# A change to a kernel

A Trainium2 kernel in raw Bass. Each change is traced through the code before it is run; then its result is given, and at the end why.

## The inputs

From the reference program:

~~~python
kernel_name = 'mk_vit_tower_d1_tok_img768_r4_8bcfc3'
~~~

The reference program's inputs, by name, type and shape:

~~~text
x: float32 [64, 3, 224, 224]
L0_tok_W: float32 [768, 192]
L0_tok_b: float32 [192]
L0_tok_pos_table: float32 [197, 192]
L0_tok_class_token: float32 [1, 1, 192]
L0_attn_w_qkv: float32 [576, 192]
L0_attn_b_qkv: float32 [576]
L0_attn_w_proj: float32 [192, 192]
L0_attn_b_proj: float32 [192]
L0_ffn_w1: float32 [192, 96]
L0_ffn_b1: float32 [96]
L0_ffn_w2: float32 [96, 8]
L0_ffn_b2: float32 [8]
L0_ffn_down_w: float32 [8, 192, 256]
L0_ffn_down_b: float32 [8, 256]
L0_ffn_up_w: float32 [8, 256, 192]
L0_ffn_gamma: float32 [192]
L0_ffn_beta: float32 [192]
~~~

## The kernel

This version passes the check below. Parts that the changes do not touch are left out, as marked.

~~~python
from contextlib import ExitStack
import numpy as np
import concourse.bass as bass
from concourse import mybir
F32 = mybir.dt.float32
BF16 = mybir.dt.bfloat16
F16 = mybir.dt.float16
I32 = mybir.dt.int32
U32 = mybir.dt.uint32
ALU = mybir.AluOpType
ACT = mybir.ActivationFunctionType
AXL = mybir.AxisListType
RMAX = bass.bass_isa.ReduceOp.max
B, C_IMG, HW, PATCH = 64, 3, 224, 16
D = 192
SIDE = HW // PATCH
SEQ = SIDE * SIDE + 1
TOK = B * SEQ
HEADS, HD = 12, 16
SLOT = 32
GRP = 3
PB = 16
NG = SIDE // 2
ROWS = 2 * B
# ... lines 25 to 31 left out
D1 = D - 128
KB = D1 + 3
# ... lines 34 to 43 left out
NTILES = 108
NOWHERE = 1 << 24
R = 6
# ... lines 47 to 55 left out
STAMP = 69
# ... lines 57 to 59 left out
VP = 2 * HEADS * SLOT
VW = 2 * VP + 2 * D
def need(eng, sem, value):
    if isinstance(value, int) and value <= 0:
        return
    eng.wait_ge(sem, value)
def need_apart(eng, sem, value, tick):
    need(eng, sem, value)
    if not isinstance(value, int):
        eng.sem_inc(tick, 1)
# ... lines 70 to 118 left out
def turn_maxima(nc, p, bank, values, n, sem):
    nc.tensor.transpose(bank[0:n, 0:128], values, p.idf[:]).then_inc(sem, 1)
# ... lines 121 to 125 left out
def make_link(eng, sem, start=0):
    count = [start]
    def link(ins):
        count[0] += 1
        ins.then_inc(sem, 1)
        eng.wait_ge(sem, count[0])
    return link
class Program:
    def __init__(self, nc, ctx, ins, out):
# ... lines 135 to 138 left out
        sb = self.sb
        self.hD = nc.dram_tensor("h_rows", (B, SEQ, D), F32, kind="Internal").ap()
        self.h2D = nc.dram_tensor("h2_rows", (B, SEQ, D), F32, kind="Internal").ap()
        self.qD = nc.dram_tensor("q_ints", (COUPLES, 128, 2 * GRP, SEQ), BF16, kind="Internal").ap()
        self.kD = nc.dram_tensor("k_ints", (COUPLES, 128, 2 * GRP, SEQ), BF16, kind="Internal").ap()
        self.vD = nc.dram_tensor("v_ints", (COUPLES, 128, VW), BF16, kind="Internal").ap()
        self.idf = sb("ident_f32", [128, 128], f)
        self.idb = sb("ident_bf16", [128, 128], BF16)
        self.sc = sb("scalars", [128, 48], f)
        self.wp0 = sb("w_proj_q0", [128, D], BF16)
        self.wp1 = sb("w_proj_q1", [KB, D], BF16)
# ... lines 150 to 155 left out
    def sb(self, name, shape, dt, ctx=None):
        return (ctx or self.ctx).enter_context(self.nc.sbuf_tensor(name, shape, dt))
    def ps(self, name, shape, dt, ctx):
        return ctx.enter_context(self.nc.psum_tensor(name, shape, dt))
    def sems(self, ctx, prefix, names):
        sems = [ctx.enter_context(self.nc.semaphore(f"{prefix}_{n}")) for n in names.split()]
        if ctx is self.early:
            self.earlier += sems
        return sems
    def far(self, ctx, name, shape, dt):
        return ctx.enter_context(self.nc.sbuf_tensor(name, shape, dt, side="right"))
    def col(self, n, p0=0, p1=128):
        return self.sc[p0:p1, n:n + 1]
(C_ZMAX, C_WMAX, C_PMAX, C_SX, C_SW, C_SP, C_IX, C_IW, C_IP, C_SXW, C_QM, C_KM, C_VM, C_SQ, C_SK, C_SV,
 C_IQ, C_IK, C_IV, C_CQ, C_CK, C_CV, C_ALPHA, C_NALPHA, C_LMIN, C_SA, C_LNSA, C_IALPHA, C_SAV, C_OM, C_SO,
 C_IO, C_CO, C_SOUT, C_TMP, C_MQ, C_CQK, C_MIN, C_EPS, C_ISOUT, C_ONES, C_TOP) = range(42)
def embed(p):
    nc, I = p.nc, p.ins
    with ExitStack() as c:
# ... lines 175 to 186 left out
        (w_in, tab_in, cls_in, id_s, tab_s, cls_s, tab_out, xs_ready, tp_done, xt_ready, mm_done, h_ready, st_done, ag_done,
         g_done, h_out, cls_out) = p.sems(
            p.early, "a", "w_in tab_in cls_in id_s tab_s cls_s tab_out xs_ready tp_done xt_ready mm_done h_ready st_done ag_done "
            "g_done h_out cls_out")
        x_in = p.sems(p.early, "a", "x_in0 x_in1")
        pos_in = p.sems(p.early, "a", "pos_in0 pos_in1")
        x = I["x"].rearrange("b c (g e r) w -> g c b e (r w)", g=NG, r=PATCH)
        h_dst = p.hD[:, 1:, :].rearrange("b (g e wp) d -> g b e (wp d)", g=NG, wp=SIDE)
        with nc.Block() as block:
            @block.sync
            def _(sp):
# ... lines 198 to 200 left out
                def positions(g):
                    rows = p.posD[2 * SIDE * g:2 * SIDE * (g + 1), :].rearrange("(o e w) d -> o e (w d)", o=1, e=2)
                    sp.dma_start(posb[:, g % 2].rearrange("p w d -> p (w d)"),
                                 rows.broadcast_to([B, 2, SIDE * D])).then_inc(pos_in[g % 2], 16)
# ... lines 205 to 220 left out
            def _(act):
                pos = I["L0_tok_pos_table"]
                act.dma_start(table, pos[1:, :].rearrange("(hp wp) d -> hp wp d", hp=SIDE)).then_inc(tab_in, 16)
                act.dma_start(bias[:], I["L0_tok_b"].rearrange("(o d) -> o d", o=1).broadcast_to([2 * NG, D])).then_inc(tab_in, 16)
                act.dma_start(w_tok[:], I["L0_tok_W"].rearrange("(k f) d -> f k d", f=128)).then_inc(w_in, 16)
                act.dma_start(p.cls[:], I["L0_tok_class_token"].rearrange("a b d -> (a b) d").broadcast_to([128, D])).then_inc(cls_in, 16)
                act.dma_start(crow[:], pos[0:1, :].broadcast_to([128, D])).then_inc(cls_in, 16)
# ... lines 228 to 230 left out
                act.dma_start(p.hD[:, 0, :], p.cls[0:B, :]).then_inc(cls_out, 16)
                for t in range(NG * SIDE):
                    act.wait_ge(tp_done, t + 1)
                    need(act, mm_done, t - 1)
                    nc.scalar.copy(xt[:, t % 2, :].rearrange("p (a n) -> p a n", a=2),
                                   tp[t % 2][:, :, 0:3 * ROWS]).then_inc(xt_ready, 1)
# ... lines 237 to 239 left out
            def _(pool):
                pool.memset(p.idf[:], 0.0).then_inc(id_s, 1)
# ... lines 242 to 245 left out
                pool.tensor_copy(p.idb[:], p.idf[:]).then_inc(id_s, 1)
# ... lines 247 to 306 left out
def normalise(p):
    nc, I = p.nc, p.ins
    NT = NG * SIDE
    with ExitStack() as c:
# ... lines 311 to 314 left out
        cst = p.sb("class_stats", [128, 16], F32, c)
        w_rows = p.sb("w_rows", [128, 5, D], F32, c)
        w_tail = p.sb("w_tail", [128, 2, D], F32, c)
        wq = p.sb("w_rows_q", [128, 7, D], BF16, c)
        cw0 = p.sb("w_qkv0", [128, 3 * D], BF16, c)
        brow = p.sb("bias_row", [1, 3 * D], F32, c)
        bres = p.sb("bias_rest", [1, 3 * D], F32, c)
        bpart = p.sb("bias_parts", [1, 3, 3 * D], BF16, c)
        y = p.sb("y", [ROWS, 2, 2, D], F32, c)
        cy = p.sb("class_y", [128, D], F32, c)
        cq = p.sb("class_q", [128, D], BF16, c)
        pm = p.sb("partition_max", [128, 3], F32, c)
        mx = p.sb("qkv_max", [128, NG, 5, PAIRS], F32, c)
        pa = [p.ps(f"pa{k}", [128, 4, 128], F32, c) for k in range(2)]
# ... lines 329 to 337 stand in the diff
        CUTS = [ND * w // (SIDE // 2) for w in range(SIDE // 2 + 1)]
        def chunk(j):
            return min(128, 3 * D - j * 128)
        def columns(g):
            return (1 + 2 * SIDE * g, 2 * SIDE) if g else (0, 2 * SIDE + 1)
        x0, x1 = p.x0, p.x1
        cw1 = p.cw1
        p.cw0 = cw0
        with nc.Block() as block:
            @block.sync
            def _(sp):
                w = I["L0_attn_w_qkv"]
                sp.dma_start(w_rows[:, 0:4, :], w[0:512, :].rearrange("(t o) c -> o t c", o=128)).then_inc(ld, 16)
                sp.dma_start(w_rows[0:64, 4, :], w[512:576, :]).then_inc(ld, 16)
                sp.dma_start(w_tail[:, 0, :], I["L0_attn_w_proj"][0:128, :]).then_inc(ld, 16)
                sp.dma_start(w_tail[0:64, 1, :], I["L0_attn_w_proj"][128:192, :]).then_inc(ld, 16)
                sp.dma_start(brow[:], I["L0_attn_b_qkv"].rearrange("(o d) -> o d", o=1)).then_inc(ld, 16)
                sp.wait_ge(b_in, 1)
                for j in range(3):
                    sp.dma_start(cw1[D1 + j:D1 + j + 1, :], bpart[0:1, j, :]).then_inc(b_mv, 16)
                sp.wait_ge(b_mv, 48)
            @block.scalar
            def _(act):
                act.wait_ge(eps_ok, 1)
                act.activation(t1[:], p.mv[:, :, 1], ACT.Sqrt, bias=p.col(C_EPS, 0, ROWS)).then_inc(chain_a, 1)
                act.activation(cst[:, 10:11], cst[:, 7:8], ACT.Sqrt, bias=p.col(C_EPS)).then_inc(chain_a, 1)
                act.wait_ge(rows_ok, 1)
                for t in range(NG * SIDE // 2):
# ... lines 366 to 368 left out
                        ins = act.activation(y[:, t % 2, u, :], p.h[:, at, :], ACT.Identity, scale=rstd[:, at:at + 1],
                                             bias=t0[:, at:at + 1])
                    ins.then_inc(y_ready, 1)
            @block.gpsimd
# ... lines 373 to 384 stand in the diff
                    rows = 128 if t < 4 else 64
                    nc.tensor.transpose(pw[:, 0, t * 128:t * 128 + rows], wq[0:rows, t, 0:128], p.idb[0:rows, 0:rows])
                    nc.tensor.transpose(pw[0:D1, 1, t * 128:t * 128 + rows], wq[0:rows, t, 128:D], p.idb[0:rows, 0:rows])
                for t in range(2):
                    rows = 128 if t < 1 else 64
                    nc.tensor.transpose(pw[:, 2, t * 128:t * 128 + rows], wq[0:rows, 5 + t, 0:128], p.idb[0:rows, 0:rows])
                    last = nc.tensor.transpose(pw[0:D1, 3, t * 128:t * 128 + rows], wq[0:rows, 5 + t, 128:D],
                                               p.idb[0:rows, 0:rows])
                pe.wait_ge(cls_t, 1)
# ... lines 394 to 407 stand in the diff
                    need_apart(pe, q_max, ND * g + d - 1, tick_t)
                    first, n = columns(g)
                    for k, (q, j) in enumerate(DOUBLES[d]):
                        m = slice(j * 128, j * 128 + chunk(j))
                        o = pq[0:chunk(j), 2 * (d % 2) + k, 0:PB * n].rearrange("p (b x) -> p b x", b=PB)
                        images = slice(PB * q, PB * (q + 1))
# ... lines 414 to 422 stand in the diff
                        if t + 1 < NG * SIDE // 2:
                            turn(t + 1)
                        if g:
                            for d in range(CUTS[w2], CUTS[w2 + 1]):
# ... lines 427 to 429 left out
                pe.wait_ge(max_ok, 3)
                turn_maxima(nc, p, bank, pm[:], 3, red2)
                pe.wait_ge(max_ok, 4)
                spread_maxima(nc, p, bank, 3, red2)
            @block.vector
            def _(dve):
                link = make_link(dve, chain)
# ... lines 437 to 454 stand in the diff
                mean = p.mv[:, :, 0]
                link(dve.tensor_tensor(p.hmax[:], p.hmax[:], mean, ALU.subtract))
                link(dve.tensor_tensor(p.hmin[:], mean, p.hmin[:], ALU.subtract))
                link(dve.tensor_tensor(t0[:], p.hmax[:], p.hmin[:], ALU.max))
                link(dve.tensor_tensor(t0[:], t0[:], rstd[:], ALU.mult))
                link(dve.tensor_tensor(cst[:, 8:9], cst[:, 8:9], cst[:, 6:7], ALU.subtract))
                link(dve.tensor_tensor(cst[:, 9:10], cst[:, 6:7], cst[:, 9:10], ALU.subtract))
                link(dve.tensor_tensor(cst[:, 8:9], cst[:, 8:9], cst[:, 9:10], ALU.max))
# ... lines 463 to 468 stand in the diff
                dve.sem_inc(max_ok, 1)
                dve.wait_ge(red, 2)
                link(dve.tensor_scalar(p.sc[:, C_SX:C_SX + 3], bank[:, 128:131], 1.0 / QMAX, FLOOR, ALU.mult, ALU.max))
                link(dve.reciprocal(p.sc[:, C_IX:C_IX + 3], p.sc[:, C_SX:C_SX + 3]))
                link(dve.tensor_tensor(p.col(C_SXW), p.col(C_SX), p.col(C_SW), ALU.mult))
                link(dve.tensor_scalar(rstd[:], rstd[:], p.col(C_IX, 0, ROWS), None, ALU.mult))
                link(dve.tensor_tensor(t0[:], mean, rstd[:], ALU.mult))
                link(dve.tensor_scalar(t0[:], t0[:], -1.0, None, ALU.mult))
                dve.sem_inc(rows_ok, 1)
                link(dve.tensor_tensor(cst[:, 10:11], cst[:, 10:11], p.col(C_IX), ALU.mult))
                link(dve.tensor_scalar(cy[:], p.cls[:], cst[:, 6:7], cst[:, 10:11], ALU.subtract, ALU.mult))
                link(dve.tensor_scalar(cq[:], cy[:], MAGIC, MAGIC, ALU.add, ALU.subtract))
                dve.sem_inc(cls_t, 1)
                for src, dst, rows, s in ((w_rows[:, 0:4], wq[:, 0:4], 128, C_IW), (w_rows[0:64, 4:5], wq[0:64, 4:5], 64, C_IW),
                                          (w_tail[:, 0:1], wq[:, 5:6], 128, C_IP), (w_tail[0:64, 1:2], wq[0:64, 6:7], 64, C_IP)):
# ... lines 484 to 511 stand in the diff
                    dve.wait_ge(t_done, t + 1)
                    for dst, src, rows in ((x0, pa[b][:, 0:2, :], 128), (x1, pa[b][0:D1, 2:4, :], D1)):
                        first = 1 + 2 * SIDE * g + 4 * w2
# ... lines 515 to 520 stand in the diff
                    to = mx[0:chunk(j), g, j:j + 2, q] if j < 4 else mx[0:chunk(j), g, j, q:q + 2]
                    dve.tensor_reduce(to, pq[0:chunk(j), 2 * (d % 2):2 * (d % 2) + 2, 0:PB * columns(g)[1]],
# ... lines 523 to 529 stand in the diff
                for d in range(ND):
                    maxima(NG - 1, d)
                dve.wait_ge(q_max, ND * NG)
                link(dve.tensor_reduce(cst[:, 0:5], mx[:].rearrange("p g j q -> p j g q"), op=ALU.max, axis=AXL.XY))
                link(dve.tensor_copy(pm[:, 0:1], cst[:, 0:1]))
# ... lines 535 to 538 left out
                dve.sem_inc(max_ok, 1)
                dve.wait_ge(red2, 1)
                reduce_maxima(dve, p, bank, 3, link, C_TOP)
                dve.sem_inc(max_ok, 1)
                dve.wait_ge(red2, 2)
                s3 = p.sc[:, C_SQ:C_SQ + 3]
                link(dve.tensor_scalar(s3, bank[:, 128:131], p.col(C_SXW), 1.0 / QMAX, ALU.mult, ALU.mult))
                link(dve.tensor_scalar(s3, s3, FLOOR, None, ALU.max))
                link(dve.reciprocal(p.sc[:, C_IQ:C_IQ + 3], s3))
                link(dve.tensor_scalar(p.sc[:, C_CQ:C_CQ + 3], p.sc[:, C_IQ:C_IQ + 3], p.col(C_SXW), None, ALU.mult))
# ... lines 549 to 556 stand in the diff
                link(dve.tensor_tensor(cst[:, 15:16], cst[:, 15:16], p.col(C_CK), ALU.mult))
                link(dve.tensor_tensor(p.col(C_CQK), cst[:, 14:15], cst[:, 15:16], ALU.add))
def attend_maxima(p):
    nc = p.nc
# ... lines 561 to 572 stand in the diff
        re = p.sb("end_rows", [128, 2, 4, GRP], F32, c)
        gone = p.sb("exps_summed", [128, 2, 4, SEQ], F32, c)
        pqk = p.ps("pqk", [128, 2, 512], F32, c)
        ps = [p.ps(f"s{j}", [128, 4, 256], F32, c) for j in range(3)]
        (qk_done, y_ready, used, l_ready, x_ready, s_ready, max_done, nb_ready, exp_done, zero, masks, l_int,
         tick_p) = p.sems(
            p.early, "c", "qk_done y_ready used l_ready x_ready s_ready max_done nb_ready exp_done zero masks l_int "
            "tick_p")
        kk_in = p.sems(p.early, "c", "kk_in0 kk_in1")
        saved = p.sems(p.early, "c", "saved0 saved1")
        vsaved = p.sems(p.early, "c", "vsaved0 vsaved1")
# ... lines 584 to 590 stand in the diff
                        sp.wait_ge(used, 7 * n + 3)
                        for a in range(4):
                            lo = SLOT * a
                            sp.dma_start(kk[lo:lo + HD, s], qk[lo + HD:lo + SLOT, s]).then_inc(kk_in[s], 16)
# ... lines 595 to 597 left out
                        sp.dma_start(p.kD[bass.ds(n, 1)].rearrange("o p x t -> p (o x t)"),
                                     kk[:, s].rearrange("p g t -> p (g t)")).then_inc(saved[s], 16)
                        sp.wait_ge(used, 7 * n + 7)
                        sp.dma_start(p.vD[bass.ds(n, 1)].rearrange("o p x -> p (o x)"), vs[:, s]).then_inc(vsaved[s], 16)
                repeat(sp, COUPLES // 2, body)
                for s in range(2):
                    sp.wait_ge(saved[s], 32 * COUPLES // 2)
# ... lines 605 to 617 stand in the diff
                        need_apart(pool, s_ready, UNITS * (n - 1), tick_p)
                    need_apart(pool, y_ready, 6 * n + g + 1, tick_p)
                    pool.tensor_scalar(qk[:, s, g], y[:, g % 2], p.col(C_MQ), None, ALU.subtract).then_inc(used, 1)
                def copies(n, s):
                    need_apart(pool, qk_done, 6 * (n - 1), tick_p)
                    for x, xl, rows in ((p.x0, xl0, 128), (p.x1, xl1, KB)):
                        v = x[:, bass.ds(2 * n, 2), :]
                        to = xl[:, s].rearrange("p (k m t) -> p k m t", k=2, m=2)
                        pool.tensor_copy(to[:, 0], v[:, :, 128:192]).then_inc(x_ready, 1)
                        pool.tensor_copy(to[:, 1, :, 0:60].rearrange("p m (o t) -> p m o t", t=5),
                                         v[:, :, 192:SEQ].rearrange("p m (o t) -> p m o t", o=1).broadcast_to(
                                             [rows, 2, 12, 5])).then_inc(x_ready, 1)
                def stamps(n, s):
                    need_apart(pool, used, 7 * n + 3, tick_p)
                    for m in range(2):
                        pool.tensor_tensor(stamped(lq, s, m), ends(qk, s, m), rows_mask(rq), ALU.mult).then_inc(l_ready, 1)
# ... lines 634 to 641 left out
                def values_second(n, s):
                    need_apart(pool, y_ready, 6 * n + 5, tick_p)
                    for m in range(2):
                        half = slice(64 * m, 64 * m + 64)
                        need_apart(pool, used, 7 * n + 4 + m, tick_p)
                        for a in range(2):
                            src = y[half, 0, 0:D].rearrange("p (j w) -> p j w", w=2 * HD)[:, :, HD * a:HD * a + HD]
                            to = vs[half, s, VP + m * VP // 2:VP + (m + 1) * VP // 2]
# ... lines 650 to 702 left out
            def _(pe):
# ... lines 704 to 718 left out
                def values_second(n, s):
                    need(pe, y_ready, 6 * n + 3)
                    pe.wait_ge(x_ready, 4 * n + 4)
                    o = pqk[:, 0, 0:D]
                    nc.tensor.matmul(o, xl0[:, s, 0:128], p.wv0[:], start=True, stop=False)
                    nc.tensor.matmul(o, xl1[:, s, 0:128], p.cw1[:, 2 * D:3 * D], start=False, stop=True).then_inc(qk_done, 1)
                def values_last(n, s):
# ... lines 726 to 728 left out
                    nc.tensor.matmul(o, xl1[:, s, 128:256], p.cw1[:, 2 * D:3 * D], start=False, stop=True).then_inc(qk_done, 1)
                def scores(i, s, w):
# ... lines 731 to 741 left out
                    else:
                        for b in range(2):
                            lo = SLOT * (2 * (u % 2) + b)
                            for g in (0, 1) if u < 8 else (2,):
                                k = 2 * b + g if u < 8 else 2 * b + (u == LAST_UNIT and b == 0)
                                for m in range(2):
                                    ins = nc.tensor.matmul(o[64 * m:64 * m + 64, k, 0:SEQ],
                                                           qk[lo:lo + HD, s, g, m * SEQ + 128:m * SEQ + 192],
                                                           kk[lo:lo + HD, s, g, m * SEQ:(m + 1) * SEQ], start=True, stop=True)
                    if u == LAST_UNIT:
                        pe.wait_ge(l_ready, 2 * n + 2)
                        for g in range(GRP):
                            for m in range(2):
# ... lines 755 to 761 stand in the diff
                values_second(0, 0)
                values_last(0, 0)
                def body(i, last):
                    for s in range(2):
# ... lines 766 to 782 left out
            def _(act):
                alpha = act.alloc_register("alpha")
                act.reg_load(alpha, p.sc[0:1, C_ALPHA:C_ALPHA + 1].bitcast(I32))
                def body(i, last):
                    for s in range(2):
                        n = 2 * i + s
                        for w in range(UNITS):
# ... lines 790 to 793 left out
                            for k, to in places(u):
                                act.activation(gone[:, v % 2, k], ps[v % 3][:, k, 0:SEQ], ACT.Exp, scale=alpha,
                                               bias=nb[:, s, to:to + 1],
                                               accum_out=p.lsum[:, bass.ds(n * TILES + to, 1)]).then_inc(exp_done, 1)
                repeat(act, COUPLES // 2, body)
            @block.vector
            def _(dve):
                one = p.idf[:]
                dve.reduce_sum(rq[:], one.rearrange("p (a q) -> p a q", q=SLOT)[:, :, 0:HD], axis=AXL.X).then_inc(masks, 1)
# ... lines 803 to 812 stand in the diff
                    w = 2 * SEQ if f < GRP else 2 * D if f == GRP else D
                    dve.tensor_scalar(y[:, f % 2, 0:w], pqk[:, f % 2, 0:w], p.col(C_CQK if f < GRP else C_CV),
                                      p.col(C_MQ), ALU.mult, ALU.add).then_inc(y_ready, 1)
                def maxima(i, s, w):
# ... lines 817 to 820 left out
                    if u == LAST_UNIT:
                        dve.tensor_reduce(m[:, LASTS:TILES], o[:, 0, 0:SEQ], op=ALU.max, axis=AXL.X).then_inc(max_done, 1)
# ... lines 823 to 827 left out
                    dve.tensor_reduce(columns(m, u), src, op=ALU.max, axis=AXL.X).then_inc(max_done, 1)
# ... lines 829 to 838 left out
def attend(p):
# ... lines 840 to 842 left out
    with ExitStack() as c0:
# ... lines 844 to 849 left out
        def place_second(sp, a, m, lo, hi, sem):
            to = p.qD[lo:hi, SLOT * a + HD:SLOT * a + HD + 3, :, 128:192].rearrange("n k (g m) t -> m (k g) n t", m=2)[m]
            sp.dma_start(to, turned[72 + 9 * a:81 + 9 * a, lo:hi, 64 * m:64 * m + 64]).then_inc(sem, 16)
        def place_last(sp, a, k, m, j, sem):
            lo, hi = spans[j]
            to = p.qD[lo:hi, SLOT * a + HD + k, :, 192:SEQ].rearrange("n (g m) t -> m n g t", m=2)[m]
            rows = last_rows[j][k * (hi - lo):(k + 1) * (hi - lo), 64 * m + 15 * a:64 * m + 15 * a + 15]
            sp.dma_start(to, rows.rearrange("n (g t) -> n g t", t=5)).then_inc(sem, 16)
        with ExitStack() as c:
# ... lines 859 to 865 left out
            chain, low, red, lnd, split, turn, out_a, out_v = p.sems(p.ctx, "d", "chain low red lnd split turn out_a out_v")
            at_first = p.sems(p.ctx, "d", "at_first_sp at_first_act")
            wide = parts[:, :, 0:72].rearrange("p n (a k x) -> p n a k x", a=4, k=3)
            half = parts[:, :, 72:108].rearrange("p n (a k x) -> p n a k x", a=4, k=3)
            with nc.Block() as block:
# ... lines 871 to 883 left out
                def _(act):
# ... lines 885 to 894 left out
                    for j in (1, 3):
                        act.wait_ge(turn, 8 * j + 8 + 2)
# ... lines 897 to 899 left out
                def _(pe):
# ... lines 901 to 904 left out
                    for j, (lo, hi) in enumerate(spans):
                        pe.wait_ge(split, j + 1)
                        nc.tensor.transpose(pl[j][:], last_parts[j][:].rearrange("p k n -> p (k n)"), p.idb[:]).then_inc(turn, 1)
                        for n in range(lo, hi):
                            nc.tensor.transpose(pt[n // 8][:, n % 8, :], parts[:, n], p.idb[:]).then_inc(turn, 1)
                @block.vector
                def _(dve):
# ... lines 912 to 914 left out
                    dve.sem_inc(low, 1)
# ... lines 916 to 918 left out
                    dve.sem_inc(low, 1)
                    for j, (lo, hi) in enumerate(spans):
# ... lines 921 to 937 left out
                        dve.sem_inc(split, 1)
                        if j == 0:
                            dve.wait_ge(turn, FIRST + 1)
# ... lines 941 to 946 left out
                            dve.sem_inc(low, 1)
                            link(dve.tensor_tensor(p.col(C_SAV), p.col(C_SA), p.col(C_SV), ALU.mult))
                    dve.wait_ge(turn, FIRST + 2)
                    dve.tensor_copy(last_rows[1][:], pl[1][:]).then_inc(out_v, 1)
                    dve.wait_ge(turn, 8 + 2)
                    dve.tensor_copy(turned[:, FIRST:8], pt[0][:, FIRST:8]).then_inc(out_v, 1)
                    dve.wait_ge(turn, 24 + 2)
# ... lines 954 to 958 left out
        with ExitStack() as c:
# ... lines 960 to 968 left out
            pa = p.ps("po_images", [128, 2, 256], F32, c)
            pb = p.ps("po_rest", [128, 512], F32, c)
            (init_v, init_p, l_ready, s_ready, e_ready, p_dve, p_pool, o_done, o_out, o_abs, chain, red, placed, apart, tick_v,
             tick_p) = p.sems(
                p.ctx, "e", "init_v init_p l_ready s_ready e_ready p_dve p_pool o_done o_out o_abs chain red placed apart tick_v "
                "tick_p")
            qk_in = p.sems(p.ctx, "e", "qk_in0 qk_in1")
            v_in = p.sems(p.ctx, "e", "v_in0 v_in1")
# ... lines 977 to 990 left out
            with nc.Block() as block:
                @block.sync
                def _(sp):
                    def unfold(n):
                        sp.wait_ge(o_out, 3 * n + 3)
                        sp.dma_start(p.o1[0:D1, bass.ds((2 * n + 1) * SEQ, SEQ)],
                                     p.o1[D1:128, bass.ds(2 * n * SEQ, SEQ)]).then_inc(apart, 16)
# ... lines 998 to 1008 left out
                    sp.dma_start(p.brow[D1:KB], p.ins["L0_attn_b_proj"].rearrange("(o d) -> o d", o=1).broadcast_to([3, D])).then_inc(
# ... lines 1010 to 1012 left out
                    sp.dma_start(p.w2[:], p.ins["L0_ffn_w2"]).then_inc(p.gate_in, 16)
                    sp.dma_start(p.b1[:], p.ins["L0_ffn_b1"].rearrange("(d o) -> d o", o=1)).then_inc(p.gate_in, 16)
                    sp.dma_start(p.b2[:], p.ins["L0_ffn_b2"].rearrange("(o d) -> o d", o=1).broadcast_to([128, EXP])).then_inc(
# ... lines 1016 to 1156 left out
                def _(dve):
                    dve.reduce_sum(rk[:], p.idf[:].rearrange("p (a q) -> p a q", q=SLOT), axis=AXL.X).then_inc(init_v, 1)
# ... lines 1159 to 1172 left out
                    def peaks(n):
                        dve.wait_ge(o_out, 3 * n + 3)
                        dve.tensor_reduce(om[:, bass.ds(2 * n, 2)],
                                          p.o0[:, bass.ds(2 * n * SEQ, 2 * SEQ)].rearrange("p (m t) -> p m t", m=2), op=ALU.max,
                                          axis=AXL.X, apply_absolute_value=True).then_inc(o_abs, 1)
                        dve.tensor_reduce(om[:, bass.ds(n + B, 1)], p.o1[:, bass.ds(2 * n * SEQ, SEQ)], op=ALU.max,
                                          axis=AXL.X, apply_absolute_value=True).then_inc(o_abs, 1)
# ... lines 1180 to 1207 left out
def blocks(eng, body, slots=2):
# ... lines 1209 to 1237 left out
    def link(ins):
        count[0] += 1
        ins.then_inc(sem, 1)
        eng.wait_ge(sem, base + count[0])
# ... lines 1242 to 1244 left out
def project(p, c):
# ... lines 1246 to 1251 left out
    bpart = p.sb("b_proj_parts", [KB, 4, D], BF16, c)
# ... lines 1253 to 1261 left out
    brow, w1a, w1b, w2, b1, b2 = p.brow, p.w1a, p.w1b, p.w2, p.b1, p.b2
# ... lines 1263 to 1275 left out
    idf = p.sb("row_index_f", [128, 8], F32, c)
# ... lines 1277 to 1495 left out
        link = make_link(dve, bch)
# ... lines 1497 to 1506 left out
        link(dve.scalar_tensor_tensor(out=bpart[rows, 3], in0=bpart[rows, 1], scalar=p.idf[rows, D1 + 1:D1 + 2],
                                      in1=bpart[rows, 3], op0=ALU.mult, op1=ALU.add))
        link(dve.scalar_tensor_tensor(out=p.wp1[rows], in0=bpart[rows, 2], scalar=p.idf[rows, D1 + 2:D1 + 3],
                                      in1=bpart[rows, 3], op0=ALU.mult, op1=ALU.add))
# ... lines 1511 to 1556 left out
def plan(p, c, far):
# ... lines 1558 to 1566 left out
    done = p.far(far, "list_is_over", [1, 8, NTILES], F32)
# ... lines 1568 to 1608 left out
        link = make_link(dve, chain)
# ... lines 1610 to 1657 left out
        link = make_link(dve, gchain)
# ... lines 1659 to 1679 left out
def experts(p, c, far):
    nc = p.nc
    T = TROWS // 128
# ... lines 1683 to 1685 left out
    to = p.far(far, "row_places", [128, R, T], I32)
# ... lines 1687 to 1695 left out
    (zt, zhs, zls, dn, gs, ghs, gls, up, ys, pl, tick_p, tick_s) = p.sems(
        p.ctx, "h", "zt zhs zls dn gs ghs gls up ys pl tick_p tick_s")
    z_in = p.sems(p.ctx, "h", " ".join(f"z_in{k}" for k in range(R)))
    sent = p.sems(p.ctx, "h", " ".join(f"sent{k}" for k in range(R)))
# ... lines 1700 to 1721 left out
    def gpsimd(pool):
        def places(i, k):
            need_apart(pool, z_in[k], 16 * i + 16, tick_p)
            need_apart(pool, sent[k], 16 * T * i, tick_p)
            pool.tensor_copy(to[:, k], zin[:, k, :, D:D + 1].rearrange("p t o -> p (t o)")).then_inc(pl, 1)
# ... lines 1727 to 1837 left out
    def vector(dve):
        def rest_of_z(i, k):
# ... lines 1840 to 1843 left out
            dve.tensor_tensor(zl[:, b], pt[b][:, 0], zh[:, b, 0], ALU.subtract).then_inc(zls, 1)
            dve.tensor_tensor(zh[D1:128, b, 1], pt[b][0:D1, 1], zh[0:D1, b, 1], ALU.subtract).then_inc(zls, 1)
        def split_g(i, k):
# ... lines 1847 to 1852 left out
            dve.tensor_tensor(gl[:, k % G], g[:, b], gh[:, k % G], ALU.subtract).then_inc(gls, 1)
# ... lines 1854 to 1861 left out
def finish(p, c):
# ... lines 1863 to 1874 left out
    pw = [p.ps(f"weighted{k}", [128, 4, 256], F32, c) for k in range(2)]
# ... lines 1876 to 1882 left out
    (init, w_in, zr, first, second, wsum, rsum, sts, ags, ves, rsd, nms, ns, gb, ys, zd, tick_v, tick_t) = p.sems(
        p.ctx, "i", "init w_in zr first second wsum rsum sts ags ves rsd nms ns gb ys zd tick_v tick_t")
    h_in = p.sems(p.ctx, "i", "h_in0 h_in1 h_in2 h_in3")
    a_in = p.sems(p.ctx, "i", "a_in0 a_in1 a_in2 a_in3")
    b_in = p.sems(p.ctx, "i", "b_in0 b_in1 b_in2 b_in3")
    o_out = p.sems(p.ctx, "i", "o_out0 o_out1 o_out2 o_out3")
# ... lines 1889 to 1891 left out
    def sync(sp):
        sp.dma_start(gam[:], I["L0_ffn_gamma"].rearrange("(o d) -> o d", o=1).broadcast_to([128, D])).then_inc(w_in, 16)
        sp.dma_start(bet[:], I["L0_ffn_beta"].rearrange("(o d) -> o d", o=1).broadcast_to([128, D])).then_inc(w_in, 16)
# ... lines 1895 to 2029 left out
def build(nc, ins, out):
    with ExitStack() as ctx:
        p = Program(nc, ctx, ins, out)
        with ExitStack() as c:
# ... lines 2034 to 2040 left out
            far = lambda name, shape, dt: mid.enter_context(nc.sbuf_tensor(name, shape, dt, side="right"))
# ... lines 2042 to 2044 left out
            far = lambda name, shape, dt: after.enter_context(nc.sbuf_tensor(name, shape, dt, side="right"))
            p.x0 = far("xq_t0", [128, B, SEQ], BF16)
            p.x1 = far("xq_t1", [KB, B, SEQ], BF16)
            p.x0f = p.x0[:].rearrange("p b t -> p (b t)")
            p.x1f = p.x1[:].rearrange("p b t -> p (b t)")
            p.wslot0 = far("w_slots0", [128, GRP, 4, SLOT], BF16)
# ... lines 2051 to 2056 stand in the diff
        p.o0 = p.far(mid, "channels_t0", [128, (NBLK + 1) * BLK], F32)
        p.o1 = p.far(mid, "channels_t1", [128, (NBLK + 1) * BLK], F32)
        p.brow = p.sb("b_proj_rows", [KB, D], F32)
        p.w1a = p.sb("gate_w1a", [128, GATE], F32)
        p.w1b = p.sb("gate_w1b", [D1, GATE], F32)
        p.w2 = p.sb("gate_w2", [GATE, EXP], F32)
        p.b1 = p.sb("gate_b1", [GATE, 1], F32)
        p.b2 = p.sb("gate_b2", [128, EXP], F32)
        p.gate_in, = p.sems(p.ctx, "l", "gate_in")
# ... lines 2066 to 2078 left out
def last_stages(p, mid):
    nc = p.nc
    p.counted, p.cleared, p.tabled, p.padded, p.hi, p.lo, p.weighed = p.sems(
# ... lines 2082 to 2090 left out
    far, banks = ExitStack(), ExitStack()
# ... lines 2092 to 2149 left out
~~~

## The check

Each version is built for the chip and then run in the instruction-level simulator with its race detector on. The run must end, and the outputs must be finite and agree with the reference within bounds. A version can fail by a data race, a semaphore race, a deadlock, NaN or inf, wrong values, a read of memory that it has not written, or a refusal by the build. The simulator fills memory that was never written with NaN and refuses most reads of bytes that still belong to an earlier tile. The race detector takes semaphore waits and drains, with what follows from them, as order. Queue order serves between TensorE's matmuls and transposes, except in the row-tile case below; on another engine it does not order a compute instruction's write after an earlier compute instruction's read, whatever the distance. It also counts as data races, when nothing orders them, two engines on one PSUM bank and 32-partition quadrant, reads included; two matmuls from different row tiles of one tiling mode into one bank and quadrant; and two Pool instructions in which different Q7 cores both read or both write the same 16 partitions, the cores being counted from each operand's start partition. A wait on an engine's compute instruction covers its earlier compute instructions. Most reads of SBUF or PSUM bytes last written under another tensor's name are refused, padding included.

## Change 1, to the kernel above

~~~diff
--- before.py
+++ after.py
@@ -329,9 +329,9 @@
         pq = p.ps("pq", [128, 5, 512], F32, c)
         bank = p.ps("maxima", [128, 512], F32, c)
         (ld, chain, chain_a, red, w_t, w_ok, b_in, b_mv, y_ready, t_done, x_ready, cls_t,
-         q_done, q_max, red2, eps_ok, max_ok, rows_ok, ones_ok, tick_t) = p.sems(
+         q_done, q_max, red2, eps_ok, max_ok, rows_ok, ones_ok, cw_ok, laid, bch, tick_t) = p.sems(
             p.early, "b", "ld chain chain_a red w_t w_ok b_in b_mv y_ready t_done x_ready cls_t "
-            "q_done q_max red2 eps_ok max_ok rows_ok ones_ok tick_t")
+            "q_done q_max red2 eps_ok max_ok rows_ok ones_ok cw_ok laid bch tick_t")
         DOUBLES = ([((q, j), (q, j + 1)) for q in range(PAIRS) for j in (0, 2)]
                    + [((q, 4), (q + 1, 4)) for q in range(0, PAIRS, 2)])
         ND = len(DOUBLES)
@@ -373,12 +373,44 @@
             def _(pool):
                 pool.memset(x1[D1:KB], 1.0).then_inc(ones_ok, 1)
                 pool.wait_ge(ones_ok, 1)
+                link = make_link(pool, bch)
+                pool.wait_ge(rows_ok, 1)
+                pool.wait_ge(ld, 80)
+                link(pool.tensor_scalar(brow[:], brow[:], p.col(C_IX, 0, 1), p.col(C_IW, 0, 1), ALU.mult, ALU.mult))
+                link(pool.tensor_copy(bpart[:, 0], brow[:]))
+                link(pool.tensor_tensor(bres[:], brow[:], bpart[:, 0], ALU.subtract))
+                link(pool.tensor_copy(bpart[:, 1], bres[:]))
+                link(pool.tensor_tensor(bres[:], bres[:], bpart[:, 1], ALU.subtract))
+                link(pool.tensor_copy(bpart[:, 2], bres[:]))
+                pool.sem_inc(b_in, 1)
+                pool.wait_ge(b_mv, 48)
+                pool.wait_ge(cw_ok, 1)
+                for to, w in ((p.wslot0, cw0), (p.wslot1, cw1)):
+                    for t in range(2):
+                        link(pool.tensor_copy(to[:].rearrange("p g a w -> p (g a) w")[:, :, HD * t:HD * t + HD],
+                                              w[:, t * D:(t + 1) * D].rearrange("p (s d) -> p s d", d=HD)))
+                link(pool.tensor_copy(p.wv0[:], cw0[:, 2 * D:3 * D]))
+                for k in range(2):
+                    pool.tensor_copy(p.kk[:, k].rearrange("p g t -> p (g t)"),
+                                     p.col(C_ONES).broadcast_to([128, GRP * 2 * SEQ])).then_inc(laid, 1)
+                for v in (p.lq, p.xl0, p.xl1, p.vs):
+                    pool.memset(v[:], 0.0).then_inc(laid, 1)
+                pool.wait_ge(laid, 6)
             @block.tensor
             def _(pe):
                 pe.wait_ge(max_ok, 1)
                 turn_maxima(nc, p, bank, pm[:], 3, red)
                 pe.wait_ge(max_ok, 2)
                 spread_maxima(nc, p, bank, 3, red)
+                def turn(t):
+                    b = t % 2
+                    pe.wait_ge(y_ready, t + 1)
+                    need(pe, x_ready, t - 1)
+                    for u in range(2):
+                        nc.tensor.transpose(pa[b][:, u, 0:ROWS], y[:, b, u, 0:128], p.idf[0:ROWS, 0:ROWS])
+                        done = nc.tensor.transpose(pa[b][0:D1, 2 + u, 0:ROWS], y[:, b, u, 128:D], p.idf[0:ROWS, 0:ROWS])
+                    done.then_inc(t_done, 1)
+                turn(0)
                 pe.wait_ge(w_ok, 1)
                 pw = pq[:].bitcast(BF16)
                 for t in range(5):
@@ -394,14 +426,6 @@
                 nc.tensor.transpose(pw[:, 4, 0:2], cq[0:2, 0:128], p.idb[0:2, 0:2])
                 last = nc.tensor.transpose(pw[0:D1, 4, 128:130], cq[0:2, 128:D], p.idb[0:2, 0:2])
                 last.then_inc(w_t, 1)
-                def turn(t):
-                    b = t % 2
-                    pe.wait_ge(y_ready, t + 1)
-                    need(pe, x_ready, t - 1)
-                    for u in range(2):
-                        nc.tensor.transpose(pa[b][:, u, 0:ROWS], y[:, b, u, 0:128], p.idf[0:ROWS, 0:ROWS])
-                        done = nc.tensor.transpose(pa[b][0:D1, 2 + u, 0:ROWS], y[:, b, u, 128:D], p.idf[0:ROWS, 0:ROWS])
-                    done.then_inc(t_done, 1)
                 def channels(g, d):
                     if d == 0:
                         need_apart(pe, x_ready, 7 * (g + 1), tick_t)
@@ -414,9 +438,9 @@
                         nc.tensor.matmul(o, cw0[:, m], x0[:, images, first:first + n], start=True, stop=False)
                         last = nc.tensor.matmul(o, cw1[:, m], x1[:, images, first:first + n], start=False, stop=True)
                     last.then_inc(q_done, 1)
-                turn(0)
                 pe.wait_ge(w_ok, 2)
                 pe.wait_ge(ones_ok, 1)
+                pe.wait_ge(b_mv, 48)
                 for g in range(NG):
                     for w2 in range(SIDE // 2):
                         t = g * (SIDE // 2) + w2
@@ -437,18 +461,13 @@
                 link(dve.memset(p.sc[:], 0.0))
                 link(dve.memset(p.col(C_EPS), LN_EPS))
                 link(dve.memset(mx[:], 0.0))
+                slots = p.idf[:].rearrange("p (h s) -> p h s", s=SLOT)
+                link(dve.reduce_sum(p.col(C_ONES), slots[:, :, HD:HD + 3], axis=AXL.XY))
                 link(dve.bn_stats(cst[:, 0:6], p.cls[:]))
                 link(dve.bn_aggr(cst[:, 6:8], cst[:, 0:6]))
                 dve.sem_inc(eps_ok, 1)
                 link(dve.tensor_reduce(cst[:, 8:9], p.cls[:], op=ALU.max, axis=AXL.X))
                 link(dve.tensor_reduce(cst[:, 9:10], p.cls[:], op=ALU.min, axis=AXL.X))
-                dve.wait_ge(ld, 80)
-                link(dve.tensor_reduce(pm[:, 1:2], w_rows[:, 0:4, :], op=ALU.max, axis=AXL.XY, apply_absolute_value=True))
-                link(dve.tensor_reduce(cst[0:64, 12:13], w_rows[0:64, 4, :], op=ALU.max, axis=AXL.X, apply_absolute_value=True))
-                link(dve.tensor_tensor(pm[0:64, 1:2], pm[0:64, 1:2], cst[0:64, 12:13], ALU.max))
-                link(dve.tensor_reduce(pm[:, 2:3], w_tail[:, 0, :], op=ALU.max, axis=AXL.X, apply_absolute_value=True))
-                link(dve.tensor_reduce(cst[0:64, 13:14], w_tail[0:64, 1, :], op=ALU.max, axis=AXL.X, apply_absolute_value=True))
-                link(dve.tensor_tensor(pm[0:64, 2:3], pm[0:64, 2:3], cst[0:64, 13:14], ALU.max))
                 dve.wait_ge(chain_a, 2)
                 link(dve.reciprocal(rstd[:], t1[:]))
                 link(dve.reciprocal(cst[:, 10:11], cst[:, 10:11]))
@@ -463,6 +482,13 @@
                 link(dve.tensor_tensor(pm[:, 0:1], cst[:, 8:9], cst[:, 10:11], ALU.mult))
                 link(dve.tensor_reduce(cst[0:ROWS, 11:12], t0[:], op=ALU.max, axis=AXL.X))
                 link(dve.tensor_tensor(pm[0:ROWS, 0:1], pm[0:ROWS, 0:1], cst[0:ROWS, 11:12], ALU.max))
+                dve.wait_ge(ld, 80)
+                link(dve.tensor_reduce(pm[:, 1:2], w_rows[:, 0:4, :], op=ALU.max, axis=AXL.XY, apply_absolute_value=True))
+                link(dve.tensor_reduce(cst[0:64, 12:13], w_rows[0:64, 4, :], op=ALU.max, axis=AXL.X, apply_absolute_value=True))
+                link(dve.tensor_tensor(pm[0:64, 1:2], pm[0:64, 1:2], cst[0:64, 12:13], ALU.max))
+                link(dve.tensor_reduce(pm[:, 2:3], w_tail[:, 0, :], op=ALU.max, axis=AXL.X, apply_absolute_value=True))
+                link(dve.tensor_reduce(cst[0:64, 13:14], w_tail[0:64, 1, :], op=ALU.max, axis=AXL.X, apply_absolute_value=True))
+                link(dve.tensor_tensor(pm[0:64, 2:3], pm[0:64, 2:3], cst[0:64, 13:14], ALU.max))
                 dve.sem_inc(max_ok, 1)
                 dve.wait_ge(red, 1)
                 reduce_maxima(dve, p, bank, 3, link, C_TOP)
@@ -484,28 +510,6 @@
                     link(dve.tensor_scalar(src, src, p.col(s, 0, rows), MAGIC, ALU.mult, ALU.add))
                     link(dve.tensor_scalar(dst, src, MAGIC, None, ALU.subtract))
                 dve.sem_inc(w_ok, 1)
-                link(dve.tensor_scalar(brow[:], brow[:], p.col(C_IX, 0, 1), p.col(C_IW, 0, 1), ALU.mult, ALU.mult))
-                link(dve.tensor_copy(bpart[:, 0], brow[:]))
-                link(dve.tensor_tensor(bres[:], brow[:], bpart[:, 0], ALU.subtract))
-                link(dve.tensor_copy(bpart[:, 1], bres[:]))
-                link(dve.tensor_tensor(bres[:], bres[:], bpart[:, 1], ALU.subtract))
-                link(dve.tensor_copy(bpart[:, 2], bres[:]))
-                dve.sem_inc(b_in, 1)
-                dve.wait_ge(w_t, 1)
-                pw = pq[:].bitcast(BF16)
-                link(dve.tensor_copy(cw0[:], pw[:, 0, 0:3 * D]))
-                link(dve.tensor_copy(cw1[0:D1, :], pw[0:D1, 1, 0:3 * D]))
-                link(dve.tensor_copy(p.wp0[:], pw[:, 2, 0:D]))
-                link(dve.tensor_copy(p.wp1[0:D1], pw[0:D1, 3, 0:D]))
-                link(dve.tensor_copy(x0[:, :, 0:1], pw[:, 4, 0:1].rearrange("p (a b) -> p a b", a=1).broadcast_to([128, B, 1])))
-                link(dve.tensor_copy(x1[0:D1, :, 0:1], pw[0:D1, 4, 128:129].rearrange("p (a b) -> p a b", a=1).broadcast_to([D1, B, 1])))
-                dve.wait_ge(b_mv, 48)
-                for to, w in ((p.wslot0, cw0), (p.wslot1, cw1)):
-                    for t in range(2):
-                        link(dve.tensor_copy(to[:].rearrange("p g a w -> p (g a) w")[:, :, HD * t:HD * t + HD],
-                                             w[:, t * D:(t + 1) * D].rearrange("p (s d) -> p s d", d=HD)))
-                link(dve.tensor_copy(p.wv0[:], cw0[:, 2 * D:3 * D]))
-                dve.sem_inc(w_ok, 1)
                 def spread(g, w2):
                     t = g * (SIDE // 2) + w2
                     b = t % 2
@@ -515,6 +519,17 @@
                         ins = dve.tensor_scalar(dst[0:rows, :, first:first + 4].rearrange("p b (u e) -> p b u e", e=2),
                                                 src.rearrange("p u (b e) -> p b u e", e=2), MAGIC, MAGIC, ALU.add, ALU.subtract)
                     ins.then_inc(x_ready, 1)
+                spread(0, 0)
+                dve.wait_ge(w_t, 1)
+                pw = pq[:].bitcast(BF16)
+                link(dve.tensor_copy(cw0[:], pw[:, 0, 0:3 * D]))
+                link(dve.tensor_copy(cw1[0:D1, :], pw[0:D1, 1, 0:3 * D]))
+                link(dve.tensor_copy(p.wp0[:], pw[:, 2, 0:D]))
+                link(dve.tensor_copy(p.wp1[0:D1], pw[0:D1, 3, 0:D]))
+                link(dve.tensor_copy(x0[:, :, 0:1], pw[:, 4, 0:1].rearrange("p (a b) -> p a b", a=1).broadcast_to([128, B, 1])))
+                link(dve.tensor_copy(x1[0:D1, :, 0:1], pw[0:D1, 4, 128:129].rearrange("p (a b) -> p a b", a=1).broadcast_to([D1, B, 1])))
+                dve.sem_inc(cw_ok, 1)
+                dve.sem_inc(w_ok, 1)
                 def maxima(g, d):
                     dve.wait_ge(q_done, ND * g + d + 1)
                     (q, j), _ = DOUBLES[d]
@@ -523,7 +538,8 @@
                                       op=ALU.max, axis=AXL.X, apply_absolute_value=True).then_inc(q_max, 1)
                 for g in range(NG):
                     for w2 in range(SIDE // 2):
-                        spread(g, w2)
+                        if g or w2:
+                            spread(g, w2)
                         if g:
                             for d in range(CUTS[w2], CUTS[w2 + 1]):
                                 maxima(g - 1, d)
@@ -549,8 +565,6 @@
                 link(dve.tensor_scalar(p.col(C_ALPHA), p.col(C_SQ), p.col(C_SK), HD ** -0.5, ALU.mult, ALU.mult))
                 link(dve.tensor_scalar(p.col(C_NALPHA), p.col(C_ALPHA), -1.0, None, ALU.mult))
                 link(dve.memset(p.col(C_MQ), MAGIC))
-                slots = p.idf[:].rearrange("p (h s) -> p h s", s=SLOT)
-                link(dve.reduce_sum(p.col(C_ONES), slots[:, :, HD:HD + 3], axis=AXL.XY))
                 link(dve.reduce_sum(cst[:, 14:15], slots[:, :, 0:HD], axis=AXL.XY))
                 link(dve.reduce_sum(cst[:, 15:16], slots[:, :, HD:SLOT], axis=AXL.XY))
                 link(dve.tensor_tensor(cst[:, 14:15], cst[:, 14:15], p.col(C_CQ), ALU.mult))
@@ -561,12 +575,8 @@
     with ExitStack() as c:
         y = p.sb("qkv_y", [128, 2, 2 * SEQ], F32, c)
         qk = p.sb("qk_int", [128, 2, GRP, 2 * SEQ], BF16, c)
-        kk = p.sb("k_int", [128, 2, GRP, 2 * SEQ], BF16, c)
-        lq = p.sb("q_ends", [128, 2, 2, GRP * STAMP], BF16, c)
-        xl0 = p.sb("x_ends0", [128, 2, 256], BF16, c)
-        xl1 = p.sb("x_ends1", [KB, 2, 256], BF16, c)
+        kk, lq, xl0, xl1, vs = p.kk, p.lq, p.xl0, p.xl1, p.vs
         vl = p.sb("v_ends", [128, D], BF16, c)
-        vs = p.sb("v_slots", [128, 2, VW], BF16, c)
         nb = p.sb("neg_shift", [128, 2, TILES], F32, c)
         na = p.sb("neg_alpha", [128, 4], F32, c)
         rq = p.sb("q_rows", [128, 4], F32, c)
@@ -584,7 +594,7 @@
         with nc.Block() as block:
             @block.sync
             def _(sp):
-                sp.wait_ge(masks, 5)
+                sp.wait_ge(masks, 3)
                 def body(i, last):
                     for s in range(2):
                         n = 2 * i + s
@@ -605,13 +615,9 @@
                     sp.wait_ge(vsaved[s], 16 * COUPLES // 2)
             @block.gpsimd
             def _(pool):
-                pool.memset(lq[:], 0.0).then_inc(zero, 1)
-                pool.memset(xl0[:], 0.0).then_inc(zero, 1)
-                pool.memset(xl1[:], 0.0).then_inc(zero, 1)
                 pool.tensor_copy(na[:], p.col(C_NALPHA).broadcast_to([128, 4])).then_inc(zero, 1)
-                pool.memset(vs[:], 0.0).then_inc(zero, 1)
-                pool.wait_ge(zero, 5)
-                pool.wait_ge(masks, 5)
+                pool.wait_ge(zero, 1)
+                pool.wait_ge(masks, 3)
                 def integers(n, s, i, g):
                     if g == 0:
                         need_apart(pool, saved[s], 32 * i, tick_p)
@@ -755,7 +761,7 @@
                                 ins = nc.tensor.matmul(o[64 * m:64 * m + 64, 0, 0:SEQ], lq[:, s, m, 64 * g:64 * g + 64],
                                                        kk[:, s, g, m * SEQ:(m + 1) * SEQ], start=(g == 0), stop=(g == GRP - 1))
                     ins.then_inc(s_ready, 1)
-                pe.wait_ge(masks, 5)
+                pe.wait_ge(masks, 3)
                 for g in range(GRP):
                     integers(0, g)
                 values_first(0)
@@ -803,10 +809,7 @@
                 for m in range(2):
                     dve.reduce_sum(re[:, m].rearrange("p a g -> p (a g)"),
                                    one[:, 64 * m:64 * m + 60].rearrange("p (x t) -> p x t", t=5), axis=AXL.X).then_inc(masks, 1)
-                for s in range(2):
-                    dve.tensor_copy(kk[:, s].rearrange("p g t -> p (g t)"),
-                                    p.col(C_ONES).broadcast_to([128, GRP * 2 * SEQ])).then_inc(masks, 1)
-                dve.wait_ge(masks, 5)
+                dve.wait_ge(masks, 3)
                 def rounded(n, f):
                     dve.wait_ge(qk_done, 6 * n + f + 1)
                     need(dve, used, 7 * n + (-1, 0, 1, 2, 3, 4)[f])
@@ -2051,6 +2054,11 @@
             p.wslot1 = far("w_slots1", [KB, GRP, 4, SLOT], BF16)
             p.wv0 = far("w_v0", [128, D], BF16)
             p.cw1 = far("w_qkv1", [KB, 3 * D], BF16)
+            p.kk = far("k_int", [128, 2, GRP, 2 * SEQ], BF16)
+            p.lq = far("q_ends", [128, 2, 2, GRP * STAMP], BF16)
+            p.xl0 = far("x_ends0", [128, 2, 256], BF16)
+            p.xl1 = far("x_ends1", [KB, 2, 256], BF16)
+            p.vs = far("v_slots", [128, 2, VW], BF16)
             normalise(p)
         with after:
             attend_maxima(p)
~~~

### Trace

1. The hunks in order.
 - (a) Semaphores `cw_ok`, `laid` and `bch` are added in `normalise`.
 - (b) Pool takes the bias split (`brow`, `bres`, `bpart`), the copies into `p.wslot0`, `p.wslot1` and `p.wv0`, the fill of `p.kk`, and zeroes of `lq`, `xl0`, `xl1`, `vs`.
 - (c) On PE `turn` is defined earlier and `turn(0)` goes before `w_ok` 1.
 - (d) PE gains `pe.wait_ge(b_mv, 48)`.
 - (e) On DVE `C_ONES` is formed at the start, and the weight maxima with `ld` 80 move after the row maxima.
 - (f) DVE loses the bias and slot work, runs `spread(0, 0)` before `w_t`, and increments `cw_ok` and `w_ok`.
 - (g) The loop skips spread (0,0).
 - (h) `attend_maxima` takes its five buffers from `p`; `masks` goes from 5 to 3 and `zero` from 5 to 1.
 - (i) `build` allocates the five on the right side.

2. Bias inputs on Pool. `brow` arrives with `ld`: five DMAs of 16 make 80, and Pool has `pool.wait_ge(ld, 80)`. `C_IX` and `C_IW` come from the linked reciprocal over `C_IX:C_IX + 3`, and `dve.sem_inc(rows_ok, 1)` follows later links. Pool waits `rows_ok` 1. Does DVE rewrite those columns later? The later printed writes go to columns such as `C_SQ..`, `C_IQ..`, `C_CQ..`, `C_ALPHA`, `C_NALPHA`, `C_MQ` and `C_CQK`; none is `C_IX` or `C_IW`. No conflict.

3. Are the operands legal on Pool? All are in SBUF, so the Trainium skill's PSUM page, which bars GpSimd from PSUM, is respected: the reads of `pw` stayed on DVE. Both pointer scalars are fp32. Subtraction of a bf16 part from fp32 mixes dtypes, and the computation is fp32. The three-way split absorbs whichever way bf16 rounding falls, since each remainder is taken from the stored part. Values stand.

4. The b_in/b_mv cycle. Pool links six instructions (bch 1 to 6), then `b_in` 1. SP waits `b_in`, sends three rows of `bpart` into `cw1[D1 + j]`, and `b_mv` reaches 48. Pool then waits `b_mv` 48 and `cw_ok` 1. DVE reaches `cw_ok` without waiting on Pool or `b_mv`. Nothing loops back.

5. PE's reads of `cw1`. Formerly `w_ok` 2 came after DVE's `b_mv` wait. DVE no longer waits there, so rows 64 to 66 would be unordered; `pe.wait_ge(b_mv, 48)` restores the order ahead of the first `channels`. `x1[D1:KB]` keeps `ones_ok`.

6. Could the new PE/DVE order deadlock?
 - PE: maxima (red 2), `turn(0)` waits `y_ready` 1, then `w_ok` 1, weight transposes, `cls_t`, `w_t`.
 - ACT: `rows_ok` 1, then t = 0 gives `y_ready` 1. The lines opening its loop body are left out and unchanged.
 - DVE: `rows_ok`, `cls_t`, weight quantising, `w_ok` 1, then `spread(0, 0)` waits `t_done` 1, which needs only `rows_ok` and ACT.
 - Then DVE waits `w_t` 1, which needs `w_ok` 1 and `cls_t`, both already given.
 
 The chain runs through to `w_ok` 2.

7. Counts of turns and spreads. PE's loop at t = 0 calls `turn(1)`, which needs `y_ready` 2 and `x_ready` 0. At t = 1 it calls `turn(2)` into `pa[0]`, needing `x_ready` 1, which is `spread(0, 0)`. A middle trip, t = 24, calls `turn(25)` with `x_ready` 24. The last, t = 48, turns nothing. Spreads total 1 + 48 = 49, so `channels(6, 0)` with `x_ready` 49 is met. For g = 0, w2 = 0 there is no `maxima`, so the skip moves nothing else.

8. PSUM. `pa` takes two banks, `pq` five and `bank` one. While DVE reads `pa[0]` in `spread(0, 0)`, PE writes `pq` banks; these differ. `pw` is read after `w_t`, and PE writes `pq` again only after `w_ok` 2. `turn(2)` cannot enter `pa[0]` before `x_ready` 1. No shared bank in flight.

9. `spread(0, 0)` writes x columns 1 to 4 of partitions 0 to 127 (`x0`) and 0 to 63 (`x1`), while the class copies write column 0: disjoint bytes. Pool's memset covers partitions 64 to 66 of `x1`. Disjoint again.

10. `C_ONES` is linked after `memset(p.sc)` and before `rows_ok`, so Pool's broadcast reads a finished column. `p.idf` was finished by the earlier stage. `slots` is defined earlier in the same function that uses it later. No printed line rewrites the column.

11. The moved weight maxima. `pm[:, 1:2]` and `pm[:, 2:3]` are written after `ld` 80 and before `sem_inc(max_ok, 1)`, each linked. The scratch columns `cst` 12 and 13 meet nobody else. In place quantising of `w_rows` still follows. Order kept.

12. Slot copies. `cw0` and `cw1[0:D1]` are linked ahead of `cw_ok`; rows 64 to 66 come by `b_mv`. Pool and PE both only read `cw0`. The targets are read in `attend_maxima`, a later Block.

13. Pool cores. The skill's GPSIMD page warns that consecutive Pool instructions are no barrier between cores. The only operand not starting at partition 0 is `x1[D1:KB]`, and `pool.wait_ge(ones_ok, 1)` follows it. The rest start at 0, so a core keeps its own partitions. The fills are unlinked but disjoint.

14. `laid`: two copies and four memsets make 6, matching `pool.wait_ge(laid, 6)`. Shapes: `kk[:, k]` has 3 × 394 = 1182 elements, as does the broadcast.

15. `masks` in `attend_maxima`: `rq` gives 1 and `re` gives 2, total 3, matching the four changed waits. `zero` has one increment left, `na`. Might a wait for `zero` 5 stand in an unseen line? The printed waits do not show one, and PE's uses of `lq` and the ends go by `l_ready` and `x_ready`.

16. Names and life of the buffers. Each is fully written under its own new allocation before use: `kk` all 1182 per slot, the others by whole memset. The old `p.sb` lines for the same names are gone. They are entered on `after` and last through `with after: attend_maxima(p)`.

17. Space. Added during `normalise`: 4728 + 1656 + 1024 + 1024 + 7680 = 16112 bytes per partition. The full total cannot be formed, since lines are left out; x takes 2 × 25216, and the printed locals some 23 KiB. If `p.h` is a full [128, 98, 192] fp32, it is 75264, leaving tens of KiB below about 208. In `attend_maxima` the same buffers only change side. Three more semaphores are few against the 256 on the core, of which some are reserved.

18. Weighing: no fault is found. The riskiest new access is Pool and PE reading `cw1` rows 64 to 66 after DVE dropped its wait; `pool.wait_ge(b_mv, 48)` and `pe.wait_ge(b_mv, 48)` close it. Residual doubt lies in space and unseen waits. The forecast is a pass.

Verdict before the run: it passes the check (chance of passing: 86 in 100).

### Result

The version passed the check. It also gave the right result on a Trainium2 chip.

## Why change 1 passed

A near version deadlocked:

~~~text
DeadlockException: Deadlock detected!
simulate(): machine quiescent with 47 timeline(s) still parked — deadlock:
  core 0 I-4287: parked on SemWait { wait: SyncWait { sync_type: semaphore, id: 146, ant_name: Some("c_used"), wait_mode: sem_ge_imm, wait_value: Some(3), wait_reg: None }, receive_overhead_ns: 0 }
  core 0 I-4403: parked on SemWait { wait: SyncWait { sync_type: semaphore, id: 145, ant_name: Some("c_y_ready"), wait_mode: sem_ge_imm, wait_value: Some(1), wait_reg: None }, receive_overhead_ns: 35 }
[cut]
~~~

From that version to this one:

~~~diff
--- before.py
+++ after.py
@@ -762,5 +762,5 @@
                                                        kk[:, s, g, m * SEQ:(m + 1) * SEQ], start=(g == 0), stop=(g == GRP - 1))
                     ins.then_inc(s_ready, 1)
-                pe.wait_ge(masks, 5)
+                pe.wait_ge(masks, 3)
                 for g in range(GRP):
                     integers(0, g)
~~~

The place where the change could most easily have broken is the count on `masks`. It removes the two `dve.tensor_copy(kk[:, s]...)` that each incremented `masks`, so one increment from `rq` and two from the `re` loop remain: 3. All four printed waits, on SP, Pool, PE and DVE, must drop to 3, and they do. The ones in `p.kk` are now written in `normalise`, which Pool ends with `pool.wait_ge(laid, 6)`, six increments for six fills.

The near version differs in one line: PE kept `pe.wait_ge(masks, 5)`. With only 3 increments PE never reaches `integers(0, g)`, so `qk_done` never rises and DVE's `rounded` gives no `y_ready`. The message shows the downstream waits: `c_y_ready` for 1, which fits Pool's first `need_apart(pool, y_ready, 6 * n + g + 1, tick_p)`, and `c_used` for 3, which fits SP's `sp.wait_ge(used, 7 * n + 3)`. PE's own wait is not in the printed part of the message; that it is parked there follows from the count of 3 and the one-line difference.

The deciding rule comes from the code: a wait must not ask for more than the remaining increments can give.

The trace in hindsight. Step 15 decided it: "total 3, matching the four changed waits", with `zero` at one increment. Step 14 closes the other new count, 6. The bias and weight order of steps 4 to 6 also holds on recount.



Step 15 left unseen waits on `zero` open, and step 17 could not form the space total and guessed at `p.h`; the pass settles both for this build. Step 6 rested on left-out lines opening ACT's loop body, which the change does not touch.

To carry over. When a change removes instructions that increment a semaphore, recount the increments that remain and check every wait on that semaphore, on each engine, against the new total.
